# A change to a kernel

A Trainium2 kernel in raw Bass. Each change is traced through the code before it is run; then its result is given, and at the end why.

## The inputs

From the reference program:

~~~python
kernel_name = 'mk_gnn_preln_d1_gnn_r8_4cb004'
~~~

The reference program's inputs, by name, type and shape:

~~~text
x: float32 [6250, 96]
src: int32 [100000]
dst: int32 [100000]
edge_attr_4: float32 [100000, 4]
L0_gnn_W_node: float32 [96, 96]
L0_gnn_b_node: float32 [96]
L0_gnn_g_node: float32 [96]
L0_gnn_beta_node: float32 [96]
L0_gnn_W_edge: float32 [4, 96]
L0_gnn_b_edge: float32 [96]
L0_gnn_g_edge: float32 [96]
L0_gnn_beta_edge: float32 [96]
L0_gnn_W_msg: float32 [288, 96]
L0_gnn_b_msg: float32 [96]
L0_gnn_g_msg: float32 [96]
L0_gnn_beta_msg: float32 [96]
~~~

## The kernel

This version passes the check below. Parts that the changes do not touch are left out, as marked.

~~~python
import concourse.bass as bass
from concourse import mybir
from contextlib import ExitStack
N, E, C, EF = 6250, 100000, 96, 4
P = 128
TILE = P
TPG = 4
GROUP = TPG * TILE
NG = -(-E // GROUP)
NTILES = NG * TPG
LAST_EDGES = E - (NG - 1) * GROUP
LAST_TILES = -(-LAST_EDGES // TILE)
LAST_ROWS = LAST_EDGES - (LAST_TILES - 1) * TILE
EP = NG * GROUP
WIN = 96
NB = -(-(N + WIN) // P)
NP = NB * P
NQ = -(-NB // 4)
EPS = 1e-5
STACK = (("hi", "hi"), ("hi", "mid"), ("hi", "lo"), ("mid", "hi"), ("mid", "mid"), ("lo", "hi"))
EROWS = EF + 1
KROWS = len(STACK) * EROWS
TWIN = 30
REL_T, REL_G = KROWS, KROWS + 3
KX = KROWS + 6
ROWS, ROW_F = EP // 1024, 1024
ROW_LAST = E - (ROWS - 1) * ROW_F
SPLIT_F = EROWS * EP // P
OFF_N, OFF_F = 8, SPLIT_F // 8
REL_N = 2 * ROW_F // GROUP
BODY = 4
LOOPS = NG // BODY
RAW = 12
RING = 60
AHEAD = 3
IDX_W = NTILES
LN_CHUNK = 10
RAW_CHUNK = 2
NODE_CHUNK = -(-N // LOOPS)
GEN_WINS = -(-N // WIN)
M1 = C + 1
RAMP_AT = P
WN_AT = RAMP_AT + WIN
BM_AT = WN_AT + 4 * C
VEC_AT = BM_AT + C
HOT_AT = VEC_AT + 7
PACKED = HOT_AT + TWIN + WIN
P1_LOOPS = NG // 8
P1_TAIL = NG % 8 // 2
Q_LOOPS = 3
RAW_LOOPS = 3
P1_PEELED = Q_LOOPS + RAW_LOOPS
MLP_CHUNK = N // (P1_LOOPS + 1)
HW = WIN + C + 1
W_GATHER, W_SCALES, W_DIAG = (8, 4), 9, 2
def graph_layer(nc, x_rows, x_nodes, x_t, src_cols, dst_cols, dst_rows, row_bases, tile_bases, edge_rows, packed, w_edge,
                out_t):
    fp32, bf16, i32 = mybir.dt.float32, mybir.dt.bfloat16, mybir.dt.int32
    ALU, ACT, AX = mybir.AluOpType, mybir.ActivationFunctionType, mybir.AxisListType.X
    p_table = nc.dram_tensor("p_table", (NP, C), fp32, kind="Internal").ap()
    q_table = nc.dram_tensor("q_table", (NP, C), fp32, kind="Internal").ap()
    x_stack = nc.dram_tensor("x_stack", (KX, EP), bf16, kind="Internal").ap()
    with ExitStack() as ctx:
        def sb(name, shape, dt=fp32):
            return ctx.enter_context(nc.sbuf_tensor(name, shape, dt))
        def sem(name):
            return ctx.enter_context(nc.semaphore(name))
        ring = sb("ring", [P, RING * TPG * C])
        splits_at = RING * TPG * C - -(-3 * SPLIT_F // 2)
        node_at = splits_at - NB * C
        splits_slot, node_slot = splits_at // (TPG * C), node_at // (TPG * C)
        zn = ring[:, node_at:splits_at].rearrange("p (b c) -> p b c", c=C)
        raw = ring[:, 0:RAW * TPG * C].rearrange("p (b c) -> p b c", c=C)
        splits = ring[:, splits_at:splits_at + 3 * SPLIT_F // 2].bitcast(bf16).rearrange("p (s f) -> p s f", s=3)
        big_a = sb("big_a", [P, NP])
        h_t, agg = big_a[:, :], big_a[0:M1, :]
# ... lines 77 to 79 left out
        xs = sb("xs", [P, 4, 2 * GROUP], bf16)
        src_idx = sb("src_idx", [P, NTILES], i32)
        bases = sb("bases", [1, NG + NTILES], i32)
        row_base = sb("row_base", [ROWS, 10], i32)
        row_first = sb("row_first", [ROWS, 10])
        r_sb = sb("r_sb", [P, 2, 2 * GROUP])
        rel_sq = r_sb[0:ROWS, :, :]
        hm = sb("hm", [P, BODY, TPG, HW])
        rel_out = hm[:, :, :, :].rearrange("p j t w -> p (j t w)").bitcast(bf16)[0:ROWS, 0:6 * ROW_F].rearrange(
            "p (k f) -> p k f", k=6)
        w3q = sb("w3q", [P, BODY, TPG, C])
        dst_i = w3q[:, :, :, :].rearrange("p j t c -> p (j t c)").bitcast(i32)[0:ROWS, 0:ROW_F]
        hot_n = sb("hot_n", [P, 2, GROUP])
        zeros = sb("zeros", [P, NP // 10])
        gram = sb("gram", [M1, M1])
        gen_i = sb("gen_i", [P, TPG], i32)
        far4 = sb("far4", [P, TPG])
        edge_st = sb("edge_st", [C, NG, 6])
        node_st = sb("node_st", [C, P1_LOOPS + 1, 6])
        ln_buf = sb("ln_buf", [P, 2, 6 * (NB + RAW * TPG)])
        ln_st = ln_buf[:, 0, :].rearrange("p (b s) -> p b s", s=6)
        ln_w = ln_buf[:, 1, :].rearrange("p (s b) -> p s b", s=6)
        ident_b = sb("ident_b", [P, P], bf16)
        ones = sb("ones", [P, 1])
        pk = sb("pk", [P, PACKED])
        ident, ramp = pk[:, 0:P], pk[:, RAMP_AT:RAMP_AT + WIN]
        wn, w1, w2 = (pk[:, WN_AT + k * C:WN_AT + (k + 1) * C] for k in range(3))
        w3 = pk[0:C, WN_AT + 3 * C:WN_AT + 4 * C]
        bm_row, vec = pk[0:M1, BM_AT:BM_AT + C], pk[0:C, VEC_AT:VEC_AT + 7]
        we5 = sb("we5", [EROWS, M1])
        we_split = sb("we_split", [EROWS, 3, M1], bf16)
        we_stack = sb("we_stack", [P, P], bf16)
        hot_coef = sb("hot_coef", [P, WIN], bf16)
        sc = sb("sc", [C, 16])
        t_col = sb("t_col", [C, M1])
        fold = sb("fold", [C, M1])
        diag = sb("diag", [C, C])
        s_diag = sb("s_diag", [M1, C])
# ... lines 118 to 120 left out
        pa = ctx.enter_context(nc.psum_tensor("pa", [P, 2, 512], fp32))
        pb = ctx.enter_context(nc.psum_tensor("pb", [P, 2, 512], fp32))
        pc = ctx.enter_context(nc.psum_tensor("pc", [P, 2, 512], fp32))
        pd = ctx.enter_context(nc.psum_tensor("pd", [P, 2, 512], fp32))
        B_NODE, G_NODE, BT_NODE, G_EDGE, BT_EDGE, G_MSG, BT_MSG = range(7)
# ... lines 126 to 130 left out
        src_first = sem("src_first")
        src_in = sem("src_in")
        zeroed = sem("zeroed")
        h_zeroed = sem("h_zeroed")
# ... lines 135 to 144 left out
        ln_sqrt = sem("ln_sqrt")
        z_ready = sem("z_ready")
        z_turned = sem("z_turned")
        z_scales = sem("z_scales")
# ... lines 149 to 151 left out
        p_kept = sem("p_kept")
        p_stored = sem("p_stored")
        q_made = sem("q_made")
        q_kept = sem("q_kept")
# ... lines 156 to 159 left out
        split_step = sem("split_step")
        raw_done = [sem(f"raw_done{k}") for k in range(RAW // RAW_CHUNK)]
        agg_zeroed = sem("agg_zeroed")
        stack_stored = sem("stack_stored")
        we_ready = sem("we_ready")
        we_placed = sem("we_placed")
        bad_ready = sem("bad_ready")
        bad_counted = sem("bad_counted")
        flag_ready = sem("flag_ready")
        res_in = sem("res_in")
        sqrt_asked = sem("sqrt_asked")
        sqrt_done = sem("sqrt_done")
        shift_ready = sem("shift_ready")
        shift_made = sem("shift_made")
        p1_x = [sem(f"p1_x{k}") for k in range(4)]
        p1_lin = sem("p1_lin")
        p1_relu = sem("p1_relu")
        p1_stat = sem("p1_stat")
        main_ready = sem("main_ready")
        gather_done = [sem(f"gather_done{k}") for k in range(4)]
        gathered = sem("gathered")
        x_main = [sem(f"x_main{k}") for k in range(2)]
        q_in = [sem(f"q_in{k}") for k in range(4)]
        edge_lin = sem("edge_lin")
        edge_relu = sem("edge_relu")
        hot_lin = sem("hot_lin")
        hot_built = sem("hot_built")
        pre_summed = sem("pre_summed")
        pre_added = sem("pre_added")
        msg_relu = sem("msg_relu")
        win_summed = sem("win_summed")
        win_added = sem("win_added")
        gram_added = sem("gram_added")
        node_added = sem("node_added")
        gen_turn = sem("gen_turn")
        gen_x = sem("gen_x")
        gen_rows = sem("gen_rows")
# ... lines 197 to 214 left out
        N_LN = NB // LN_CHUNK
        N_RAW = RAW // RAW_CHUNK
        N_RAW_EARLY = N_RAW - Q_LOOPS
        def at(i, j):
            return i + j // BODY, j % BODY
        def num(i, j):
            return i * BODY + j
        def exists(i, j):
            return not isinstance(i, int) or 0 <= num(i, j) < NG
        def wait(eng, s, value):
            if not isinstance(value, int) or value > 0:
                eng.wait_ge(s, value)
        def tiles(i, j):
            return LAST_TILES if isinstance(i, int) and num(i, j) == NG - 1 else TPG
        def passes(eng, body):
            body(0)
            with eng.Fori(1, LOOPS - 1) as i:
                body(i)
            body(LOOPS - 1)
        assert MLP_CHUNK * (P1_LOOPS + 1) == N and NQ <= 4 * Q_LOOPS + 1
        assert RAW == 4 * RAW_LOOPS and N_RAW == N_RAW_EARLY + Q_LOOPS
        def p1_passes(eng, body, tail):
            for i in range(P1_PEELED):
                body(i)
            with eng.Fori(P1_PEELED, P1_LOOPS) as i:
                body(i)
            tail(P1_LOOPS)
        def p1_quads(i, k):
            if not isinstance(i, int) or i >= Q_LOOPS:
                return []
            u = 4 * i + k
            return [q for q in (u, u + 1) if q < NQ and (q == u or u == 4 * Q_LOOPS - 1)]
        def p1_raw_turn(i, k):
            return [NQ + 4 * (i - Q_LOOPS) + k] if isinstance(i, int) and Q_LOOPS <= i < P1_PEELED else []
        def p1_raw_table(i, k):
            return [q for t in p1_raw_turn(i, k) for q in (t - 1, t) if q >= NQ and (q < t or t == NQ + RAW - 1)]
        def p1_raw_ln(i):
            return [N_LN + N_RAW_EARLY + i] if isinstance(i, int) and i < Q_LOOPS else []
        def node_cols(i):
            return min(NODE_CHUNK, N - i * NODE_CHUNK) if isinstance(i, int) else NODE_CHUNK
        def quad(q):
            return min(4, NB - 4 * q) if q < NQ else TPG
        def rows_of(q):
            return zn[:, 4 * q:4 * q + quad(q), :] if q < NQ else raw[:, (q - NQ) * TPG:(q - NQ + 1) * TPG, :]
        def h_of(q):
            return h_t[:, 512 * q:512 * q + 128 * quad(q)] if q < NQ else hot_n[:, q % 2, :]
        def turned(q):
            return pb[0:C, q % 2, 0:128 * quad(q)] if q < NQ else pd[0:C, 1, :]
        def ln_blocks(c):
            if c < N_LN:
                return zn[:, c * LN_CHUNK:(c + 1) * LN_CHUNK, :], c * LN_CHUNK, LN_CHUNK
            k = (c - N_LN) * RAW_CHUNK * TPG
            return raw[:, k:k + RAW_CHUNK * TPG, :], NB + k, RAW_CHUNK * TPG
        def ln_quads(c):
            if c >= N_LN:
                return range(NQ + (c - N_LN) * RAW_CHUNK, NQ + (c - N_LN + 1) * RAW_CHUNK)
            return [q for q in range(NQ) if c * LN_CHUNK < 4 * q + quad(q) <= (c + 1) * LN_CHUNK]
        def ln_by_act(c):
            return LN_CHUNK // 2 if c < N_LN else 0
        def nodes(q):
            return min(512, N - 512 * q)
        def part_at(k):
            return pa[:, k % 2, :]
        def out_bank(q):
            return (pc, pb)[q % 4 // 2][0:C, q % 2, 0:nodes(q)]
        block = ctx.enter_context(nc.Block())
        @block.sync
        def _(sp):
            def stack_rows(k):
                rows = x_stack[k * EROWS:(k + 1) * EROWS, :].rearrange("r e -> (r e)")
                return rows.rearrange("(p f) -> p f", p=P)
            sp.dma_start(src_idx[:, 0:RAW * TPG], src_cols[:, 0:RAW * TPG]).then_inc(src_first, 16)
            for c in range(NB // LN_CHUNK):
                b0 = c * LN_CHUNK
# ... lines 289 to 292 left out
            sp.dma_start(edge_f, edge_rows).then_inc(edge_in, 16)
            for q in range(NQ):
                sp.wait_ge(p_kept, q + 1)
                sp.dma_start(p_table[512 * q:512 * q + 128 * quad(q), :].rearrange("(b p) c -> p b c", p=P),
                             zn[:, 4 * q:4 * q + quad(q), :]).then_inc(p_stored, 16)
            for s, name in enumerate(("hi", "mid", "lo")):
                sp.wait_ge(split_step, 2 * s + 1)
                for k, (part, _) in enumerate(STACK):
                    if part == name:
                        sp.dma_start(stack_rows(k), splits[:, s, :]).then_inc(stack_stored, 16)
            sp.wait_ge(stack_stored, 16 * len(STACK))
            sp.wait_ge(rel_ready, 1)
            for k in range(6):
                sp.dma_start(x_stack[KROWS + k:KROWS + k + 1, :].rearrange("r (p f) -> p (r f)", p=ROWS),
                             rel_out[:, k, :]).then_inc(rel_stored, 16)
            def load_p1(i, units=4):
                for k in range(units):
                    u = i * 4 + k
                    wait(sp, p1_lin, u - 3)
                    sp.dma_start(xs[0:KROWS, k, :], x_stack[0:KROWS, bass.ts(u, 2 * GROUP)]).then_inc(p1_x[k], 16)
                if isinstance(i, int) and 0 < i <= Q_LOOPS:
                    for q in [q for j in range(4) for q in p1_quads(i - 1, j)]:
                        sp.wait_ge(q_kept, q + 1)
                        sp.dma_start(q_table[512 * q:512 * q + 128 * quad(q), :].rearrange("(b p) c -> p b c", p=P),
                                     rows_of(q)).then_inc(q_stored, 16)
            for i in range(P1_PEELED + 1):
                load_p1(i)
            with sp.Fori(P1_PEELED + 1, P1_LOOPS) as i:
                load_p1(i)
            load_p1(P1_LOOPS, P1_TAIL)
            sp.wait_ge(node_made, P1_LOOPS + 1)
            sp.wait_ge(zeroed, 1)
            sp.dma_start(agg[0:C, :].rearrange("c (a b) -> c a b", b=NP // 10),
                         zeros[0:C, :].unsqueeze(1).to_broadcast([C, 10, NP // 10])).then_inc(agg_zeroed, 16)
            sp.dma_start(agg[C:M1, :].rearrange("c (a b) -> c a b", b=NP // 16),
                         zeros[C:M1, 0:NP // 16].unsqueeze(1).to_broadcast([1, 16, NP // 16])).then_inc(agg_zeroed, 16)
            def load_res(i):
                wait(sp, node_added, i)
                n = node_cols(i)
                sp.dma_start(res[:, 0:n], x_t[:, bass.ds(i * NODE_CHUNK, n)]).then_inc(res_in, 16)
            sp.wait_ge(p1_lin, NG // 2)
            sp.wait_ge(q_stored, 16 * NQ)
            sp.wait_ge(rel_stored, 16 * 6)
            sp.wait_ge(main_ready, 1)
            sp.wait_ge(flag_ready, 1)
            outside = sp.value_load(flag[0:1, 0:1], min_val=0, max_val=2 * P)
            with sp.If(outside < 1):
                for g in range(NG):
                    i, j = at(0, g)
                    if g % 2 == 0:
                        wait(sp, hot_lin, g - 2)
                        sp.dma_start(xs[0:KX, j // 2, :], x_stack[:, g * GROUP:(g + 2) * GROUP]).then_inc(
                            x_main[j // 2], 16)
                        _, at_node = nc.values_load_multi_w_load_instructions(
                            bases[0:1, NG + g * TPG:NG + (g + 2) * TPG], [mybir.EngineType.SP], min_val=0,
                            max_val=N - 1,
                            skip_runtime_bounds_check_because="a node of an edge, below N by the kind of input")
                    wait(sp, pre_summed, g - 3)
                    for t in range(tiles(0, g)):
                        sp.dma_start(w3q[M1:M1 + TWIN, j, t, :],
                                     q_table[bass.ds(at_node[g % 2 * TPG + t], TWIN), :]).then_inc(q_in[j], 16)
                    if j == BODY - 1:
                        load_res(i)
            with sp.Else():
                with sp.Fori(0, NG) as g:
                    sp.wait_ge(gen_turn, g + 1)
                    sp.dma_start(xs[0:KX, 0, 0:GROUP], x_stack[:, bass.ds(g * GROUP, GROUP)]).then_inc(gen_x, 16)
                    sp.dma_start(gen_i[:, :], dst_cols[:, bass.ds(g * TPG, TPG)]).then_inc(gen_dst, 16)
                    sp.dma_start(src_idx[:, 0:TPG], src_cols[:, bass.ds(g * TPG, TPG)]).then_inc(gen_dst, 16)
                passes(sp, load_res)
            for q in range(NQ):
                sp.wait_ge(out_ready, q + 1)
                sp.dma_start(out_t[:, 512 * q:512 * q + nodes(q)], node_t[:, 512 * q:512 * q + nodes(q)]).then_inc(
                    out_stored, 16)
            sp.wait_ge(out_stored, 16 * NQ)
        @block.gpsimd
        def _(pool):
            def gather(g, table, done):
                for t in range(tiles(0, g)):
                    tile = g * TPG + t
                    row_gather(tile % (RING * TPG), table, src_idx[:, tile:tile + 1], done)
            def row_gather(tile, table, idx, done):
                nc.gpsimd.indirect_dma_start(
                    out=ring[:, tile * C:(tile + 1) * C], out_offset=None, in_=table,
                    in_offset=bass.IndirectOffsetOnAxis(ap=idx, axis=0)).then_inc(done, 16)
            pool.wait_ge(src_first, 16)
            for g in range(RAW):
                gather(g, x_rows, raw_done[g // RAW_CHUNK])
            pool.sem_inc(gathered, RAW)
            pool.wait_ge(src_in, 16)
            pool.wait_ge(p_stored, 16 * NQ)
            pool.wait_ge(flag_ready, 1)
            outside = pool.value_load(flag[0:1, 0:1], min_val=0, max_val=2 * P)
            with pool.If(outside < 1):
                for g in range(RAW, NG + AHEAD):
                    if g < NG:
                        if g == node_slot:
                            pool.wait_ge(q_stored, 16 * NQ)
                        if g == splits_slot:
                            pool.wait_ge(stack_stored, 16 * len(STACK))
                        wait(pool, pre_added, g + 1 - RING)
                        gather(g, p_table, gather_done[g % 4])
                    h = g - AHEAD
                    if h >= RAW:
                        pool.wait_ge(gather_done[h % 4], 64 * ((h - RAW) // 4) + 16 * tiles(0, h))
                        pool.sem_inc(gathered, 1)
            with pool.Else():
                pool.wait_ge(q_stored, 16 * NQ)
                pool.wait_ge(p_kept, NQ + RAW)
                with pool.Fori(0, NG) as g:
                    pool.wait_ge(gen_turn, g + 1)
                    pool.wait_ge(gen_dst, g * 32 + 32)
                    pool.sem_inc(gen_claimed, 1)
                    for t in range(TPG):
                        row_gather(t, p_table, src_idx[:, t:t + 1], gen_rows)
                        row_gather(TPG + t, q_table, gen_i[:, t:t + 1], gen_rows)
        @block.scalar
        def _(act):
            act.dma_start(src_idx[:, RAW * TPG:NTILES], src_cols[:, RAW * TPG:NTILES]).then_inc(src_in, 16)
            act.dma_start(pk[:, :], packed).then_inc(consts_in, 16)
            act.dma_start(we5[:, :], w_edge).then_inc(we_in, 16)
# ... lines 414 to 416 left out
            def keep_h(q):
                act.wait_ge(z_turned, q + 1)
                nc.scalar.activation(h_of(q)[0:C, :], turned(q), ACT.Relu).then_inc(h_kept, 1)
            def keep_p(q):
                act.wait_ge(p_made, q + 1)
                nc.scalar.copy(rows_of(q).rearrange("p b c -> p (b c)"), pc[:, q % 2, 0:C * quad(q)]).then_inc(p_kept, 1)
            def split(s):
                act.wait_ge(split_step, 2 * s) if s else act.wait_ge(edge_in, 16)
                nc.scalar.copy(splits[:, s, :], edge_f).then_inc(split_step, 1)
            def keep_quads(c):
                for q in ln_quads(c):
                    keep_h(q)
                    if q > 0:
                        keep_p(q - 1)
                if q == NQ - 1:
                    keep_p(q)
            def ln_root(c):
                _, b0, n = ln_blocks(c)
                act.wait_ge(ln_var, c + 1)
                nc.scalar.sqrt(ln_w[:, 3, b0:b0 + n], ln_w[:, 2, b0:b0 + n]).then_inc(ln_sqrt, 1)
            ln_root(0)
            for c in range(N_LN):
                rows, b0, n = ln_blocks(c)
                act.wait_ge(z_scales, c + 1)
                for b in range(ln_by_act(c)):
                    last = nc.scalar.activation(rows[:, b, :], rows[:, b, :], ACT.Identity,
                                                bias=ln_shift[:, b0 + b:b0 + b + 1],
                                                scale=ln_rstd[:, b0 + b:b0 + b + 1])
                last.then_inc(z_by_act, 1)
                if c + 1 < N_LN:
                    ln_root(c + 1)
                if c > 0:
                    keep_quads(c - 1)
                if c == N_LN - 2:
                    split(0)
                if c == N_LN - 1:
# ... lines 453 to 464 left out
            for c in range(N_LN, N_LN + N_RAW_EARLY):
                ln_root(c)
            act.wait_ge(p_stored, 16 * NQ)
            act.wait_ge(split_step, 5)
            def p1_unit(i, k):
# ... lines 470 to 481 left out
                for q in p1_quads(i, k):
                    act.wait_ge(q_made, q + 1)
                    nc.scalar.copy(rows_of(q).rearrange("p b c -> p (b c)"),
                                   pc[:, q % 2, 0:C * quad(q)]).then_inc(q_kept, 1)
            def p1_body(i, units=4):
                for k in range(units):
                    p1_unit(i, k)
                act.wait_ge(node_made, i + 1)
                nc.scalar.activation(node_t[:, bass.ds(i * MLP_CHUNK, MLP_CHUNK)], pd[0:C, 0, 0:MLP_CHUNK], ACT.Relu,
                                     bias=vec[:, B_NODE:B_NODE + 1]).then_inc(node_relu, 1)
            p1_passes(act, p1_body, lambda i: p1_body(i, P1_TAIL))
            act.wait_ge(sqrt_asked, 1)
            nc.scalar.sqrt(sc[:, 4:6], sc[:, 2:4]).then_inc(sqrt_done, 1)
            act.wait_ge(flag_ready, 1)
            outside = act.value_load(flag[0:1, 0:1], min_val=0, max_val=2 * P)
            act.wait_ge(main_ready, 1)
            with act.If(outside < 1):
                def keep_edges(i, j):
                    i, j = at(i, j)
                    if not exists(i, j):
                        return
                    g, n = num(i, j), tiles(i, j) * TILE
                    act.wait_ge(edge_lin, g + 1)
                    wait(act, pre_summed, g - 1)
                    nc.scalar.activation(r_sb[:, j % 2, 0:n], pa[:, j % 2, 0:n], ACT.Relu).then_inc(edge_relu, 1)
                def keep_messages(i, j):
                    i, j = at(i, j)
                    if not exists(i, j):
                        return
                    g, n = num(i, j), tiles(i, j)
                    wait(act, win_summed, g - 3)
                    act.wait_ge(pre_added, g + 1)
                    nc.scalar.activation(hm[:, j, 0:n, WIN:WIN + C],
                                         pc[:, j % 2, 0:n * C].rearrange("p (t c) -> p t c", c=C),
                                         ACT.Relu).then_inc(msg_relu, 1)
                keep_edges(0, 0)
                keep_edges(0, 1)
                keep_messages(0, 0)
                def fast(i):
                    for j in range(BODY):
                        keep_edges(i, j + 2)
                        keep_messages(i, j + 1)
                passes(act, fast)
            with act.Else():
                with act.Fori(0, NG) as g:
                    act.wait_ge(gen_lin, g + 1)
                    nc.scalar.activation(r_sb[0:M1, 0, 0:GROUP], pa[0:M1, 0, :], ACT.Relu).then_inc(gen_relu, 1)
                    act.wait_ge(gen_pre, g + 1)
                    nc.scalar.activation(hm[:, 0, :, WIN:WIN + C],
                                         pc[:, 0, 0:TPG * C].rearrange("p (t c) -> p t c", c=C),
                                         ACT.Relu).then_inc(gen_msg, 1)
            act.wait_ge(sqrt_asked, 2)
            nc.scalar.sqrt(sc[:, 12:13], sc[:, 11:12]).then_inc(sqrt_done, 1)
        @block.tensor
        def _(pe):
            pe.wait_ge(consts_in, 16)
            def turn(q):
                chunk = max(c for c in range(N_LN + N_RAW) if q in ln_quads(c))
                pe.wait_ge(z_ready, chunk + 1)
                if ln_by_act(chunk):
                    pe.wait_ge(z_by_act, chunk + 1)
                wait(pe, h_kept, q - 1 if q < NQ else q)
                for b in range(quad(q)):
                    last = nc.tensor.transpose(turned(q)[:, 128 * b:128 * b + 128], rows_of(q)[:, b, :], ident[:, :])
                last.then_inc(z_turned, 1)
            def table(q, w, made):
                for b in range(quad(q)):
                    last = nc.tensor.matmul(pc[:, q % 2, C * b:C * b + C], h_of(q)[:, 128 * b:128 * b + 128], w[:, :],
                                            start=True, stop=True)
                last.then_inc(made, 1)
            turn(0)
            pe.wait_ge(h_zeroed, 16)
            for q in range(NQ):
                if q + 1 < NQ:
                    turn(q + 1)
                pe.wait_ge(h_kept, q + 1)
                wait(pe, p_kept, q - 1)
                table(q, w1, p_made)
            pe.wait_ge(p_kept, NQ)
            def place(k, part):
                wait(pe, part_off, k - 1)
                nc.tensor.matmul(part_at(k)[0:part.shape[0], 0:part.shape[1]],
                                 ident_b[0:part.shape[0], 0:part.shape[0]], part, start=True,
                                 stop=True).then_inc(part_placed, 1)
# ... lines 566 to 577 left out
            pe.wait_ge(part_off, 2 * OFF_N + REL_N)
            pe.wait_ge(we_placed, 16 * len(STACK))
            def p1_unit(i, k):
                u = i * 4 + k
# ... lines 582 to 589 left out
                for q in p1_raw_table(i, k):
                    pe.wait_ge(h_kept, q + 1)
                    pe.wait_ge(p_kept, q - 1)
                    pe.wait_ge(q_kept, NQ)
                    table(q, w1, p_made)
                for q in p1_quads(i, k):
                    wait(pe, q_kept, q - 1)
                    table(q, w2, q_made)
            def p1_body(i, units=4):
                for k in range(units):
                    p1_unit(i, k)
                wait(pe, node_relu, i)
                nc.tensor.matmul(pd[0:C, 0, 0:MLP_CHUNK], wn, h_t[:, bass.ds(i * MLP_CHUNK, MLP_CHUNK)],
                                 start=True, stop=True).then_inc(node_made, 1)
# ... lines 604 to 606 left out
            def keep_clock(n):
                for _ in range(n):
                    nc.tensor.matmul(pa[:, 1, :], ident_b[:, :], xs[:, 1, 0:GROUP], start=True, stop=True)
# ... lines 610 to 612 left out
            with pe.If(outside < 1):
# ... lines 614 to 631 left out
                def products(i, j):
                    i, j = at(i, j)
                    if not exists(i, j):
                        return
                    g, n = num(i, j), tiles(i, j)
                    pe.wait_ge(edge_relu, g + 1)
                    pe.wait_ge(q_in[j], i * (16 * TPG) + 16 * n)
                    wait(pe, msg_relu, g - 1)
                    for t in range(n):
                        last = nc.tensor.matmul(pc[:, j % 2, t * C:(t + 1) * C], r_sb[:, j % 2, t * TILE:(t + 1) * TILE],
                                                w3q[:, j, t, :], start=True, stop=True)
                    last.then_inc(pre_summed, 1)
                def window_sum(i, j):
                    g, n = num(i, j), tiles(i, j)
                    pe.wait_ge(msg_relu, g + 1)
                    wait(pe, win_added, g - 1)
                    pe.wait_ge(hot_built, g + 1)
                    for t in range(n):
                        last = nc.tensor.matmul(pd[0:M1, j % 2, 0:HW], hm[:, j, t, WIN:HW], hm[:, j, t, :],
                                                start=(t == 0), stop=(t == n - 1))
                    last.then_inc(win_summed, 1)
                edges(0, 0)
                edges(0, 1)
                products(0, 0)
                def fast(i):
                    for j in range(BODY):
                        edges(i, j + 2)
                        products(i, j + 1)
                        if isinstance(i, int) and num(i, j) >= NG - 2:
                            keep_clock(W_GATHER[num(i, j) - (NG - 2)])
                        window_sum(i, j)
# ... lines 663 to 696 left out
        def _(dve):
            steps = [0]
            def link(ins):
                steps[0] += 1
                ins.then_inc(dve_step, 1)
                dve.wait_ge(dve_step, steps[0])
            V = nc.vector
# ... lines 704 to 712 left out
            def ln_stats(c):
# ... lines 714 to 716 left out
                else:
                    dve.wait_ge(raw_done[c - N_LN], 16 * RAW_CHUNK * TPG)
                for b in range(n):
                    last = V.bn_stats(ln_st[:, b0 + b, :], rows[:, b, :])
# ... lines 721 to 726 left out
                link(V.scalar_tensor_tensor(w[:, 1, :], w[:, 0, :], C / 4.0, w[:, 1, :], ALU.mult, ALU.add))
                V.tensor_scalar(w[:, 2, :], w[:, 1, :], 1.0 / C, EPS, ALU.mult, ALU.add).then_inc(ln_var, 1)
                V.tensor_scalar(w[:, 4, :], w[:, 4, :], 0.5, None, ALU.mult)
            def ln_apply(c):
                rows, b0, n = ln_blocks(c)
                cols = slice(b0, b0 + n)
                dve.wait_ge(ln_sqrt, c + 1)
                link(V.reciprocal(ln_rstd[:, cols], ln_rstd[:, cols]))
                if ln_by_act(c):
                    V.scalar_tensor_tensor(ln_shift[:, cols], ln_mean[:, cols], -1.0, ln_rstd[:, cols], ALU.mult,
                                           ALU.mult).then_inc(z_scales, 1)
                for b in range(ln_by_act(c), n):
                    last = V.tensor_scalar(rows[:, b, :], rows[:, b, :], ln_mean[:, b0 + b:b0 + b + 1],
                                           ln_rstd[:, b0 + b:b0 + b + 1], ALU.subtract, ALU.mult)
                last.then_inc(z_ready, 1)
            def take_off(s):
                for k in range(OFF_N):
                    n = s * (OFF_N + REL_N) + k
                    part = edge_f[:, k * OFF_F:(k + 1) * OFF_F]
                    dve.wait_ge(part_placed, n + 1)
                    V.tensor_tensor(part, part, part_at(n)[:, 0:OFF_F], ALU.subtract).then_inc(part_off, 1)
                dve.wait_ge(part_off, n + 1)
                dve.sem_inc(split_step, 1)
# ... lines 750 to 799 left out
            def p1_body(i, units=4):
# ... lines 801 to 813 left out
                dve.wait_ge(node_relu, i + 1)
                V.bn_stats(node_st[:, bass.ds(i, 1), :].rearrange("c a s -> c (a s)"),
                           node_t[:, bass.ds(i * MLP_CHUNK, MLP_CHUNK)]).then_inc(node_stat, 1)
            p1_passes(dve, p1_body, lambda i: p1_body(i, P1_TAIL))
            dve.wait_ge(node_stat, P1_LOOPS + 1)
            V.bn_aggr(sc[:, 6:8], node_st[:, :, :].rearrange("c q s -> c (q s)"))
            dve.wait_ge(p1_stat, NG // 2)
            link(V.bn_aggr(sc[:, 0:2], edge_st[:, :, :].rearrange("c g s -> c (g s)")))
            V.tensor_scalar(sc[:, 2:3], sc[:, 1:2], EPS, None, ALU.add)
            V.tensor_scalar(sc[:, 3:4], sc[:, 7:8], EPS, None, ALU.add).then_inc(sqrt_asked, 1)
            dve.wait_ge(sqrt_done, 1)
            link(V.reciprocal(sc[:, 4:6], sc[:, 4:6]))
            V.tensor_tensor(sc[:, 8:9], sc[:, 4:5], vec[:, G_EDGE:G_EDGE + 1], ALU.mult)
            link(V.tensor_tensor(sc[:, 10:11], sc[:, 5:6], vec[:, G_NODE:G_NODE + 1], ALU.mult))
            V.tensor_scalar(w3q[0:C, :, :, :].rearrange("p j t c -> p (j t) c"),
                            w3.unsqueeze(1).to_broadcast([C, BODY * TPG, C]), sc[:, 8:9], None, ALU.mult)
            V.tensor_tensor(sc[:, 9:10], sc[:, 0:1], sc[:, 8:9], ALU.mult)
            link(V.tensor_tensor(sc[:, 13:14], sc[:, 6:7], sc[:, 10:11], ALU.mult))
# ... lines 832 to 837 left out
            V.memset(hm[:, :, :, HW - 1:HW], 1.0)
            dve.wait_ge(p_kept, NQ + RAW)
            dve.wait_ge(shift_made, 1)
            V.tensor_tensor(w3q[C:M1, :, :, :].rearrange("p j t c -> p (j t) c"),
                            pd[C:M1, 0, 0:C].unsqueeze(1).to_broadcast([1, BODY * TPG, C]),
                            bm_row[C:M1, :].unsqueeze(1).to_broadcast([1, BODY * TPG, C]),
                            ALU.add).then_inc(main_ready, 1)
            def add_node(i):
                n = node_cols(i)
                part = node_t[:, bass.ds(i * NODE_CHUNK, n)]
                dve.wait_ge(res_in, i * 16 + 16)
                V.scalar_tensor_tensor(part, part, sc[:, 10:11], res[:, 0:n], ALU.mult,
                                       ALU.add).then_inc(node_added, 1)
            outside = dve.value_load(flag[0:1, 0:1], min_val=0, max_val=2 * P)
            with dve.If(outside < 1):
                def build_hot(i, j):
                    i, j = at(i, j)
                    if not exists(i, j):
                        return
                    g, n = num(i, j), tiles(i, j)
                    dve.wait_ge(hot_lin, g + 1)
                    wait(dve, win_summed, g - 3)
                    V.tensor_scalar(hm[:, j, 0:n, 0:WIN], pb[:, j % 2, 0:n * WIN].rearrange("p (t w) -> p t w", w=WIN),
                                    0.0, None, ALU.max).then_inc(hot_built, 1)
                def add_gathered(i, j):
                    i, j = at(i, j)
                    if not exists(i, j):
                        return
                    g, n = num(i, j), tiles(i, j) * C
                    dve.wait_ge(pre_summed, g + 1)
                    dve.wait_ge(gathered, g + 1)
                    V.tensor_tensor(pc[:, j % 2, 0:n], pc[:, j % 2, 0:n],
                                    ring[:, bass.ds((g % RING) * (TPG * C), n)], ALU.add).then_inc(pre_added, 1)
                def add_sums(i, j, base):
                    g, n = num(i, j), tiles(i, j)
                    dve.wait_ge(win_summed, g + 1)
                    wait(dve, gram_added, g)
                    V.tensor_tensor(gram[:, :], gram[:, :], pd[0:M1, j % 2, WIN:HW], ALU.add).then_inc(gram_added, 1)
                    wait(dve, win_added, g)
                    V.tensor_tensor(agg[:, bass.ds(base, WIN)], agg[:, bass.ds(base, WIN)], pd[0:M1, j % 2, 0:WIN],
                                    ALU.add).then_inc(win_added, 1)
                for j in range(2):
                    build_hot(0, j)
                add_gathered(0, 0)
                def fast(i):
                    for j in range(BODY):
                        base = dve.value_load(bases[0:1, bass.ds(num(i, j), 1)], min_val=0, max_val=N - 1)
                        build_hot(i, j + 2)
                        add_gathered(i, j + 1)
                        add_sums(i, j, base)
                        if j == 1:
                            add_node(i)
                passes(dve, fast)
                dve.wait_ge(gram_added, NG)
                dve.wait_ge(win_added, NG)
                dve.sem_inc(messages_done, 1)
            with dve.Else():
                dve.wait_ge(src_in, 16)
                dve.sem_inc(gen_turn, 1)
                with dve.Fori(0, NG) as g:
                    dve.wait_ge(gen_dst, g * 32 + 32)
                    V.tensor_copy(far4[:, :], gen_i[:, :]).then_inc(gen_step, 1)
                    dve.wait_ge(gen_sum, g + 1)
                    dve.wait_ge(gen_rows, g * (32 * TPG) + 32 * TPG)
                    per = GEN_WINS * 2 + 3
                    V.tensor_tensor(pc[:, 0, 0:TPG * C], pc[:, 0, 0:TPG * C], ring[:, 0:TPG * C],
                                    ALU.add).then_inc(gen_step, 1)
                    dve.wait_ge(gen_step, g * per + 2)
                    V.tensor_tensor(pc[:, 0, 0:TPG * C], pc[:, 0, 0:TPG * C], ring[:, TPG * C:2 * TPG * C],
                                    ALU.add).then_inc(gen_pre, 1)
                    dve.wait_ge(gen_gram, g + 1)
                    V.tensor_tensor(gram[:, :], gram[:, :], pd[0:M1, 1, 0:M1], ALU.add).then_inc(gen_step, 1)
                    with dve.Fori(0, GEN_WINS) as w:
                        V.tensor_tensor(hm[:, 0, :, 0:WIN], far4[:, :].unsqueeze(2).to_broadcast([P, TPG, WIN]),
                                        ramp[:, :].unsqueeze(1).to_broadcast([P, TPG, WIN]),
                                        ALU.is_equal).then_inc(gen_hot, 1)
                        dve.wait_ge(gen_win, g * GEN_WINS + w + 1)
                        V.tensor_scalar(far4[:, :], far4[:, :], -float(WIN), None, ALU.add).then_inc(gen_step, 1)
                        V.tensor_tensor(agg[:, bass.ds(w * WIN, WIN)], agg[:, bass.ds(w * WIN, WIN)],
                                        pd[0:M1, 0, 0:WIN], ALU.add).then_inc(gen_step, 1)
                        dve.wait_ge(gen_step, g * per + w * 2 + 5)
                    V.memset(flag[0:1, 0:1], 0).then_inc(gen_turn, 1)
                dve.wait_ge(gen_turn, NG + 1)
                passes(dve, add_node)
                dve.sem_inc(messages_done, 1)
            link(V.tensor_tensor(diag[:, :], gram[0:C, 0:C], ident[0:C, 0:C], ALU.mult))
            link(V.tensor_reduce(sc[:, 1:2], diag[:, :], AX, ALU.add))
            V.tensor_scalar(sc[:, 0:1], gram[0:C, C:M1], 1.0 / E, None, ALU.mult)
            link(V.tensor_scalar(sc[:, 1:2], sc[:, 1:2], 1.0 / E, None, ALU.mult))
            link(V.tensor_tensor(sc[:, 2:3], sc[:, 0:1], sc[:, 0:1], ALU.mult))
            link(V.tensor_tensor(sc[:, 3:4], sc[:, 1:2], sc[:, 2:3], ALU.subtract))
            V.tensor_scalar(sc[:, 11:12], sc[:, 3:4], 0.0, EPS, ALU.max, ALU.add).then_inc(sqrt_asked, 1)
            dve.wait_ge(sqrt_done, 2)
            link(V.reciprocal(sc[:, 12:13], sc[:, 12:13]))
# ... lines 932 to 937 left out
            V.tensor_copy(s_diag[:, :], pa[0:M1, 0, 0:C]).then_inc(diag_kept, 1)
            dve.wait_ge(node_added, LOOPS)
            for q in range(NQ):
                dve.wait_ge(out_made, q + 1)
                part = node_t[:, 512 * q:512 * q + nodes(q)]
                V.scalar_tensor_tensor(part, out_bank(q), sc[:, 14:15], part, ALU.add,
                                       ALU.add).then_inc(out_ready, 1)
def kernel(**inputs):
    import numpy as _np
# ... lines 947 to 963 left out
    rows = _np.zeros((EROWS, EP), ea.dtype)
# ... lines 965 to 1000 left out
    for name in list(arrays):
        a = arrays["in_" + name] = _np.ascontiguousarray(arrays.pop(name))
        args.append(nc.dram_tensor("in_" + name, a.shape, _mybir.dt.from_np(a.dtype), kind="ExternalInput").ap())
    args.append(nc.dram_tensor("out_t", (C, N), _mybir.dt.float32, kind="ExternalOutput").ap())
# ... lines 1005 to 1008 left out
~~~

## The check

Each version is built for the chip and then run in the instruction-level simulator with its race detector on. The run must end, and the outputs must be finite and agree with the reference within bounds. A version can fail by a data race, a semaphore race, a deadlock, NaN or inf, wrong values, a read of memory that it has not written, or a refusal by the build. The simulator fills memory that was never written with NaN and refuses most reads of bytes that still belong to an earlier tile.

## Change 1, to the kernel above

~~~diff
--- before.py
+++ after.py
@@ -51,6 +51,11 @@
 RAW_LOOPS = 3
 P1_PEELED = Q_LOOPS + RAW_LOOPS
 MLP_CHUNK = N // (P1_LOOPS + 1)
+FAR = tuple(range(NG - BODY - 2, NG - BODY))
+FAR_T = len(FAR) * TPG
+FAR_BY_ACT = 88
+BACKLOG = 110
+FAR_P1 = 9 * (P1_LOOPS - P1_PEELED - 1)
 HW = WIN + C + 1
 W_GATHER, W_SCALES, W_DIAG = (8, 4), 9, 2
 def graph_layer(nc, x_rows, x_nodes, x_t, src_cols, dst_cols, dst_rows, row_bases, tile_bases, edge_rows, packed, w_edge,
@@ -99,6 +104,7 @@
         ln_buf = sb("ln_buf", [P, 2, 6 * (NB + RAW * TPG)])
         ln_st = ln_buf[:, 0, :].rearrange("p (b s) -> p b s", s=6)
         ln_w = ln_buf[:, 1, :].rearrange("p (s b) -> p s b", s=6)
+        far = ln_buf[:, :, :].rearrange("p a f -> p (a f)")[:, 0:FAR_T * C]
         ident_b = sb("ident_b", [P, P], bf16)
         ones = sb("ones", [P, 1])
         pk = sb("pk", [P, PACKED])
@@ -178,6 +184,7 @@
         main_ready = sem("main_ready")
         gather_done = [sem(f"gather_done{k}") for k in range(4)]
         gathered = sem("gathered")
+        far_in = [sem(f"far_in{k}") for k in range(len(FAR))]
         x_main = [sem(f"x_main{k}") for k in range(2)]
         q_in = [sem(f"q_in{k}") for k in range(4)]
         edge_lin = sem("edge_lin")
@@ -228,8 +235,9 @@
             return LAST_TILES if isinstance(i, int) and num(i, j) == NG - 1 else TPG
         def passes(eng, body):
             body(0)
-            with eng.Fori(1, LOOPS - 1) as i:
+            with eng.Fori(1, LOOPS - 2) as i:
                 body(i)
+            body(LOOPS - 2)
             body(LOOPS - 1)
         assert MLP_CHUNK * (P1_LOOPS + 1) == N and NQ <= 4 * Q_LOOPS + 1
         assert RAW == 4 * RAW_LOOPS and N_RAW == N_RAW_EARLY + Q_LOOPS
@@ -239,6 +247,19 @@
             with eng.Fori(P1_PEELED, P1_LOOPS) as i:
                 body(i)
             tail(P1_LOOPS)
+        def far_before(g):
+            return sum(f <= g for f in FAR) if isinstance(g, int) else 0
+        def far_part(g, first, rows, early):
+            def due(h):
+                late = (rows - first - early * BACKLOG) * (h - BACKLOG) // (FAR[0] - BACKLOG)
+                return first + (early * h if h <= BACKLOG else early * BACKLOG + late)
+            return range(due(g), due(g + 1)) if g < FAR[0] else ()
+        def far_indices(engine, p):
+            at_tile = FAR[0] * TPG
+            _, at_node = nc.values_load_multi_w_load_instructions(
+                src_idx[p:p + 1, at_tile:at_tile + FAR_T], [engine], min_val=0, max_val=N,
+                skip_runtime_bounds_check_because="a node of an edge, below N by the kind of input")
+            return at_node
         def p1_quads(i, k):
             if not isinstance(i, int) or i >= Q_LOOPS:
                 return []
@@ -315,10 +336,24 @@
                         sp.wait_ge(q_kept, q + 1)
                         sp.dma_start(q_table[512 * q:512 * q + 128 * quad(q), :].rearrange("(b p) c -> p b c", p=P),
                                      rows_of(q)).then_inc(q_stored, 16)
+            def load_far(n):
+                nonlocal far_nodes
+                p, t = FAR_BY_ACT + n // FAR_T, n % FAR_T
+                if t == 0:
+                    far_nodes = far_indices(mybir.EngineType.SP, p)
+                sp.dma_start(far[p:p + 1, t * C:(t + 1) * C], p_table[bass.ds(far_nodes[t], 1), :]).then_inc(
+                    far_in[t // TPG], 16)
+            far_nodes = None
             for i in range(P1_PEELED + 1):
                 load_p1(i)
-            with sp.Fori(P1_PEELED + 1, P1_LOOPS) as i:
+            sp.wait_ge(src_in, 16)
+            sp.wait_ge(p_stored, 16 * NQ)
+            sp.wait_ge(z_ready, N_LN + N_RAW)
+            for i in range(P1_PEELED + 1, P1_LOOPS):
                 load_p1(i)
+                for n in range(FAR_P1):
+                    if n // 9 == i - P1_PEELED - 1:
+                        load_far(n)
             load_p1(P1_LOOPS, P1_TAIL)
             sp.wait_ge(node_made, P1_LOOPS + 1)
             sp.wait_ge(zeroed, 1)
@@ -351,9 +386,13 @@
                     for t in range(tiles(0, g)):
                         sp.dma_start(w3q[M1:M1 + TWIN, j, t, :],
                                      q_table[bass.ds(at_node[g % 2 * TPG + t], TWIN), :]).then_inc(q_in[j], 16)
+                    for n in far_part(g, FAR_P1, (P - FAR_BY_ACT) * FAR_T, 0):
+                        load_far(n)
                     if j == BODY - 1:
                         load_res(i)
             with sp.Else():
+                for k in range(len(FAR)):
+                    sp.wait_ge(far_in[k], 16 * sum(n % FAR_T // TPG == k for n in range(FAR_P1)))
                 with sp.Fori(0, NG) as g:
                     sp.wait_ge(gen_turn, g + 1)
                     sp.dma_start(xs[0:KX, 0, 0:GROUP], x_stack[:, bass.ds(g * GROUP, GROUP)]).then_inc(gen_x, 16)
@@ -384,17 +423,19 @@
             pool.wait_ge(flag_ready, 1)
             outside = pool.value_load(flag[0:1, 0:1], min_val=0, max_val=2 * P)
             with pool.If(outside < 1):
-                for g in range(RAW, NG + AHEAD):
-                    if g < NG:
+                by_pool = [g for g in range(RAW, NG) if g not in FAR]
+                for n in range(len(by_pool) + AHEAD):
+                    if n < len(by_pool):
+                        g = by_pool[n]
                         if g == node_slot:
                             pool.wait_ge(q_stored, 16 * NQ)
                         if g == splits_slot:
                             pool.wait_ge(stack_stored, 16 * len(STACK))
                         wait(pool, pre_added, g + 1 - RING)
-                        gather(g, p_table, gather_done[g % 4])
-                    h = g - AHEAD
-                    if h >= RAW:
-                        pool.wait_ge(gather_done[h % 4], 64 * ((h - RAW) // 4) + 16 * tiles(0, h))
+                        gather(g, p_table, gather_done[n % 4])
+                    m = n - AHEAD
+                    if m >= 0:
+                        pool.wait_ge(gather_done[m % 4], 64 * (m // 4) + 16 * tiles(0, by_pool[m]))
                         pool.sem_inc(gathered, 1)
             with pool.Else():
                 pool.wait_ge(q_stored, 16 * NQ)
@@ -517,11 +558,20 @@
                 keep_edges(0, 0)
                 keep_edges(0, 1)
                 keep_messages(0, 0)
-                def fast(i):
-                    for j in range(BODY):
-                        keep_edges(i, j + 2)
-                        keep_messages(i, j + 1)
-                passes(act, fast)
+                def load_far(n):
+                    nonlocal far_nodes
+                    p, t = n // FAR_T, n % FAR_T
+                    if t == 0:
+                        far_nodes = far_indices(mybir.EngineType.Activation, p)
+                    act.dma_start(far[p:p + 1, t * C:(t + 1) * C], p_table[bass.ds(far_nodes[t], 1), :]).then_inc(
+                        far_in[t // TPG], 16)
+                far_nodes = None
+                act.wait_ge(src_in, 16)
+                for g in range(NG):
+                    keep_edges(0, g + 2)
+                    keep_messages(0, g + 1)
+                    for n in far_part(g, 0, FAR_BY_ACT * FAR_T, 2):
+                        load_far(n)
             with act.Else():
                 with act.Fori(0, NG) as g:
                     act.wait_ge(gen_lin, g + 1)
@@ -865,9 +915,13 @@
                         return
                     g, n = num(i, j), tiles(i, j) * C
                     dve.wait_ge(pre_summed, g + 1)
-                    dve.wait_ge(gathered, g + 1)
-                    V.tensor_tensor(pc[:, j % 2, 0:n], pc[:, j % 2, 0:n],
-                                    ring[:, bass.ds((g % RING) * (TPG * C), n)], ALU.add).then_inc(pre_added, 1)
+                    if isinstance(g, int) and g in FAR:
+                        dve.wait_ge(far_in[g - FAR[0]], 16 * P * TPG)
+                        rows = far[:, (g - FAR[0]) * (TPG * C):(g - FAR[0] + 1) * (TPG * C)]
+                    else:
+                        dve.wait_ge(gathered, g + 1 - far_before(g))
+                        rows = ring[:, bass.ds((g % RING) * (TPG * C), n)]
+                    V.tensor_tensor(pc[:, j % 2, 0:n], pc[:, j % 2, 0:n], rows, ALU.add).then_inc(pre_added, 1)
                 def add_sums(i, j, base):
                     g, n = num(i, j), tiles(i, j)
                     dve.wait_ge(win_summed, g + 1)
~~~

### Trace

1. Hunks in order.
 - Constants: `FAR`, `FAR_T`, `FAR_BY_ACT`, `BACKLOG`, `FAR_P1`.
 - `far`, a view of the first FAR_T*C columns of `ln_buf`.
 - Semaphores `far_in`, one per far group.
 - `passes` peels one more trip, LOOPS-2.
 - Helpers `far_before`, `far_part`, `far_indices`.
 - SP: `load_far`, three new waits, unrolled p1 loads, far loads in the main loop, a `far_in` wait in the Else.
 - Pool: skips `FAR` and renumbers `gather_done`.
 - ACT: main loop unrolled, with far loads per group.
 - DVE: `add_gathered` reads `far` for the far groups.

2. Numbers. NG = ceil(100000/512) = 196, LOOPS = 49, NB = 50, NQ = 13, RAW = 12, P1_LOOPS = 24, P1_PEELED = 6. So FAR = range(190, 192) = (190, 191), FAR_T = 8, FAR_P1 = 9*17 = 153. `far` needs 8*96 = 768 fp32 columns of the 2*6*98 = 1176 in `ln_buf`, so it fits with no new space.

3. Do the far writes overrun live `ln_buf` data? SP has `sp.wait_ge(z_ready, N_LN + N_RAW)` = 11, the last normalise on DVE. ACT's own reads of `ln_shift` and `ln_rstd` precede `z_by_act`, which PE's `turn` waits for before tables that lead to `p_kept` and `p_stored`; SP waits for `p_stored` at 16*13. ACT's far loads follow `main_ready`, which DVE raises later still. The printed accesses are ordered. Part of `ln_stats` is left out and is not guessed at.

4. Are indices and rows present? `src_idx[p:p+1, 760:768]` lies in the part loaded by ACT's DMA, and both engines wait for `src_in` at 16. `p_table` is complete at `p_stored` 208; ACT waited for that before p1. Index at most N = 6250 stays below 6400 rows. The generic branch overwrites only columns 0 to 3 of `src_idx`.

5. SP's share: rows 88 to 127, 40*8 = 320 loads. In p1, i runs 7..23 and issues n = 0..152. The last, n = 152, has t = 0, so row 107's indices are loaded there and n = 153 continues with them. In the main loop, `far_part(g, 153, 320, 0)` gives due(110) = 153 and due(190) = 153 + 167*80//80 = 320. All 320 are issued by g = 189. Before them at g = 189 SP waits for `pre_summed` 186, which does not depend on the far groups.

6. The Else counts: 153 = 19*8 + 1, so far_in[0] gets 77 loads and far_in[1] gets 76; the generator sums give the same values.

7. Pool: `by_pool` has 196-12-2 = 182 entries. Four semaphores with AHEAD = 3: m is waited for at n = m+3, before n = m+4 reuses it. `gathered` ends at 12+182 = 194. DVE at g = 192 waits for 193-2 = 191, and group 192 is entry 178, giving 12+179 = 191. At g = 195 it waits for 194. node_slot 32 and splits_slot 44 remain in the list. Counts agree.

8. DVE with the extra peeled trip: the Fori covers i = 1..46, and at i = 46, j = 3 `add_gathered` reaches symbolic g = 188, not a far group. Trip 47 is a Python integer: j = 1 gives g = 190, j = 2 gives g = 191, so the `g in FAR` test is taken. The keep_clock test needs num >= 194, so only trip 48 meets it.

9. The target of `dve.wait_ge(far_in[g - FAR[0]], 16 * P * TPG)` is 16*128*4 = 8192. Each far group has 128*4 loads of 16, which is exactly 8192. So every load of the group, ACT's included, must be issued before DVE can do g = 190.

10. ACT's share: rows 0 to 87, 704 loads. due(h) = 2h up to 110, then 220 + 484*(h-110)//80. First trip, g = 0: n = 0, 1. Middle, g = 110: due(110) = 220, due(111) = 226, so n = 220..225. Last, g = 189: due(189) = 220 + 38236//80 = 220 + 477 = 697, due(190) = 704, so n = 697..703. The total is right. `g < FAR[0]` makes g = 189 the last trip that issues any.

11. Is that last trip early enough? ACT's body order is:
 `keep_edges(0, g + 2)`, `keep_messages(0, g + 1)`, then `for n in far_part(...): load_far(n)`.
At g = 189, `keep_messages(0, 190)` resolves to i = 47, j = 2, g = 190, and executes `act.wait_ge(pre_added, g + 1)`, that is 191. Each printed `add_gathered` adds one to `pre_added`, so 191 needs DVE's add for group 190.

12. DVE's add for group 190 waits for far_in[0] >= 8192. The loads n = 697..703 are row p = 87, t = 1..7. Those with t = 1, 2, 3 increment far_in[0], since t // TPG = 0. They stand after the wait for 191 in ACT's stream. At that point far_in[0] holds at most 8192 - 3*16 = 8144.

13. Can ACT pass its wait and issue the loads anyway? The wait and the DMA triggers are in one instruction stream with one program counter; the Trainium skill (Trainium Architecture) says each engine has its own stream and they meet only through semaphores. The DMA page adds that semaphore waits for a DMA happen on the issuing sequencer before dispatch. So the seven loads remain unissued. SP cannot supply them: its rows start at 88. DVE, blocked at group 190, cannot raise `pre_added`.

14. Does it hold on every schedule? The cycle is fixed in program order: ACT waits for pre_added 191, DVE waits for far_in[0] 8192, and ACT's loads come after ACT's wait. Timing does not enter. It needs only the `outside < 1` branch, the fast path, which edges that fit the windows take; the Else branch has no such cycle. The flag's computation is left out, as are parts of `edges`, but neither adds to far_in.

15. Remaining places. ACT's unrolled `keep_edges` and `keep_messages` cover 2..195 and 1..195, with `exists` dropping 196 and 197, and use the same waits as the loop did. Register pressure from 8 live `far_nodes` beside 8 `at_node` on SP is not something the Trainium skill decides.

16. Weighing: the layout, counts and table ordering close. The certain fault on the fast path is the circular wait in the ACT loop at g = 189, met late in the run with no earlier race found. The forecast is a hang: ACT and DVE wait on each other, and the remaining engines stall behind them.

Verdict before the run: it deadlocks (chance of passing: 5 in 100).

### Result

The version deadlocked.

~~~text
DeadlockException: Deadlock detected!
simulate(): machine quiescent with 7 timeline(s) still parked — deadlock:
  Core 0: DVE waits for ACT, ACT waits for DVE.
  The program has branches, so an instruction said to be still to come may never run.
  Core 0: DVE is stuck at I-20283 (TensorTensor, kernel.py:924): far_in0 (Sem170) is 8144 and must be >= 8192. ACT I-18121 (DMACopy, kernel.py:566) would add 16, but comes 2 instructions after I-18116, where ACT is stuck; 2 more instructions would add to it.
  Core 0: ACT is stuck at I-18116 (Activation, kernel.py:555): pre_added (Sem183) is 190 and must be >= 191. DVE I-20283 (TensorTensor, kernel.py:924) would add 1, but DVE is stuck at it; 5 more instructions would add to it.
  Core 0: SP is stuck at I-8683 (DMACopy, kernel.py:367): node_added (Sem188) is 47 and must be >= 48. DVE I-20294 (TensorScalarPtr, kernel.py:899) would add 1, but comes 5 instructions after I-20283, where DVE is stuck; 5 more instructions would add to it.
  Core 0: PE is stuck at I-19090 (EventSemaphore, just before kernel.py:700): msg_relu (Sem184) is 190 and must be >= 191. ACT I-18116 (Activation, kernel.py:555) would add 1, but ACT is stuck at it; 5 more instructions would add to it.
  Core 0: PL is stuck at I-20591 (EventSemaphore): barrier_Pool_Activation_PE_DVE_SP_gather (Sem96) is 0 and must be >= 4. ACT I-20582 (Drain, just after kernel.py:584) would add 1, but comes 44 instructions after I-18116, where ACT is stuck; 3 more instructions would add to it.
~~~

## Trying a fix

Steps 11 to 13 found it: ACT is stuck on `pre_added` 190, needing 191; DVE on `far_in0` 8144, needing 8192. The missing 48 are ACT's own t = 1, 2, 3 loads. They must precede `keep_messages(0, 190)`; SP's loads already precede any such wait.

~~~diff
--- before.py
+++ after.py
@@ -570,7 +570,7 @@
                 for g in range(NG):
                     keep_edges(0, g + 2)
-                    keep_messages(0, g + 1)
                     for n in far_part(g, 0, FAR_BY_ACT * FAR_T, 2):
                         load_far(n)
+                    keep_messages(0, g + 1)
             with act.Else():
                 with act.Fori(0, NG) as g:
~~~

At g = 189 all seven loads are now issued after `keep_edges(0, 191)`, which ACT had already passed when it hung, and before the wait for `pre_added` 191. Both `far_in` counts then reach 8192. No count or space changes, and the loads still follow `main_ready` and the group 0 messages. The remaining risk is a fault in the last groups or the tail, which the hang kept from running. Chance of passing: 90 in 100.

The patched version passed the check.

The run confirms the cause: the patched version passed, groups 190 to 195 and the tail included; it was not run on a chip. The patch cures the fault. It gives up only the old order within a trip, since `keep_messages(0, g + 1)` now follows that trip's `load_far(n)` in every trip up to g = 189, not just in that one. ACT's share, its spread over the trips and the counts stay. The printed lines show no other place to mend.

## Why change 1 failed

A load that a consumer waits for must not stand, in one engine's stream, behind a wait that is met only once that same consumer has run; a wait for earlier groups is harmless if it is met before that consumer has run. The rule follows from program order in the code; whether a chip taking the fast branch would hang was not run. Before the change ACT issued no loads here: the consumer waited for `gathered`, raised by Pool, whose own wait, `g + 1 - RING`, trails by 60 groups.

The trace in hindsight. Steps 10 to 13 decided it, and they hold on recount.

The first result settles step 14's condition that the run takes the `outside < 1` branch, and step 15's doubt about registers, since the program was built and ran as far as group 190. The Pool counts of step 7 (182 entries, 191 at g = 192) also hold on recount, and the patched version ran through them to the end. Step 3 left part of `ln_stats` open; no race was reported before the deadlock, nor in the patched version. No second fault showed behind the first.

To carry over. When DMA loads are spread over the trips of a loop, take the last trip that issues loads and check that no semaphore wait ahead of them in the issuing engine's stream depends, directly or through another engine, on the consumer of those same loads; a lookahead such as `g + 1` moves that limit one trip earlier.
